# A change to a kernel

A Trainium2 kernel in raw Bass. Each change is traced through the code before it is run; then its result is given, and at the end why.

## The kernel

This version passes the check below. Parts that the changes do not touch are left out, as marked.

~~~python
from contextlib import ExitStack
import concourse.bass as bass
from concourse import mybir
F32 = mybir.dt.float32
F32R = mybir.dt.float32r
BF16 = mybir.dt.bfloat16
ALU = mybir.AluOpType
ACT = mybir.ActivationFunctionType
AX = mybir.AxisListType
RADD = bass.bass_isa.ReduceOp.add
P = 128
D = 256
KD = D // P
HALVES = 2
# ... lines 15 to 27 left out
PAIRS = H1 // 2
WINDOWS = 2 * H1
# ... lines 30 to 37 left out
def build(nc, x, wq0, wk0, wv0, fcT, fcb, wupT, wgateT, wdownT, pack1, bo1, qw, qb, out):
    ctx = ExitStack()
    with ctx:
# ... lines 41 to 106 left out
        memt.close()
        memb = ExitStack()
        BT = [sb(f"BT{i}", [P, CT, 2, P], F32, memb) for i in range(2)]
        MV = [sb(f"MV{i}", [P, CT, 2, P], F32, memb) for i in range(2)]
        memb.close()
        XQ1 = sb("XQ1", [P, CT, D])
        XQ2 = sb("XQ2", [P, CT, D])
        XQ_b = sb("XQ_b", [P, TILES, D], BF16)
        XQT = sb("XQT", [P, TILES, KD, P], BF16)
        OUT = sb("OUT", [P, TILES, D])
        Q_hi = sb("Q_hi", [P, 2, SEQ], F32R)
        Q_lo = sb("Q_lo", [P, 2, SEQ], F32R)
        K_hi = sb("K_hi", [P, 2, SEQ], F32R)
        K_lo = sb("K_lo", [P, 2, SEQ], F32R)
        V_hi = sb("V_hi", [P, TILES, 2 * DH], F32R)
        V_lo = sb("V_lo", [P, TILES, 2 * DH], F32R)
        SM = sb("SM", [P, 2, SEQ])
        PR = sb("PR", [P, CT, SEQ])
        PT_hi = [sb(f"PT_hi{i}", [P, CT, SEQ], F32R) for i in range(2)]
        PT_lo = [sb(f"PT_lo{i}", [P, CT, SEQ], F32R) for i in range(2)]
        memf = ExitStack()
        SIL = sb("SIL", [P, 3, SEQ], F32, memf)
        HID = sb("HID", [P, 3, SEQ], F32, memf)
        HID_hi = sb("HID_hi", [P, 3, SEQ], F32R, memf)
        HID_lo = sb("HID_lo", [P, 3, SEQ], F32R, memf)
        memf.close()
        Z_hi = [sb(f"Z_hi{i}", [P, 2, SEQ], F32R) for i in range(2)]
        Z_lo = [sb(f"Z_lo{i}", [P, 2, SEQ], F32R) for i in range(2)]
        nmax1 = sb("nmax1", [P, CT])
        sum1 = sb("sum1", [P, CT])
        rec1 = sb("rec1", [P, CT])
        xam = sb("xam", [P, TILES])
        xs = sb("xs", [P, TILES])
        xinv = sb("xinv", [P, TILES])
        W_hi = [W_hi0, sb("W_hi1", [P, 3, KD, 2 * DH], F32R)]
        W_lo = [W_lo0, sb("W_lo1", [P, 3, KD, 2 * DH], F32R)]
        WO_hi = [WO_hi0, sb("WO_hi1", [P, 2, D], F32R)]
        WO_lo = [WO_lo0, sb("WO_lo1", [P, 2, D], F32R)]
        bank = [ctx.enter_context(nc.psum_tensor(f"bank{i}", [P, 512], F32)) for i in range(8)]
        ld_x = [sem(f"ld_x{b}") for b in range(HALVES)]
        ld_qk0 = [sem(f"ld_qk0_{h}") for h in range(H0)]
        ld_v0 = [sem(f"ld_v0_{h}") for h in range(H0)]
        ld_fc, ld_bias, ld_qw = sem("ld_fc"), sem("ld_bias"), sem("ld_qw")
        warm_set = sem("warm_set")
        ld_w = [sem(f"ld_w{i}") for i in range(3)]
        ld_pack = sem("ld_pack")
        st_out = sem("st_out")
        table_set = sem("table_set")
        pool_step, consts, masks = sem("pool_step"), sem("consts"), sem("masks")
        ln_stats, ln_aggr, ln_var = sem("ln_stats"), sem("ln_aggr"), sem("ln_var")
        ln_rstd, ln_norm = sem("ln_rstd"), sem("ln_norm")
        xt_psum, xt_hi, xt_lo = sem("xt_psum"), sem("xt_hi"), sem("xt_lo")
        x_biased, x_added = sem("x_biased"), sem("x_added")
        qw_step, qw_diag = sem("qw_step"), sem("qw_diag")
        qw_psum, qw_done = sem("qw_psum"), sem("qw_done")
        pj0_psum, pj0_hi, pj0_done = sem("pj0_psum"), sem("pj0_hi"), sem("pj0_done")
        s0_psum, s0_max, s0_exp = sem("s0_psum"), sem("s0_max"), sem("s0_exp")
        e0_hi, e0_lo, r0 = sem("e0_hi"), sem("e0_lo"), sem("r0")
        o0_psum = sem("o0_psum")
        t_abs, t_sum, t_step, t_neg, t_ready = (sem(n) for n in ("t_abs", "t_sum", "t_step", "t_neg", "t_ready"))
        up_psum, gate_psum, silu_done, prod_done = (sem(n) for n in ("up_psum", "gate_psum", "silu_done", "prod_done"))
        hid_hi, hid_lo, down_done = sem("hid_hi"), sem("hid_lo"), sem("down_done")
        wa_hi, wa_dve, wa_pool = sem("wa_hi"), sem("wa_dve"), sem("wa_pool")
        wb_dve, wb_pool, bv_ready = sem("wb_dve"), sem("wb_pool"), sem("bv_ready")
        pj_psum, pj_hi, pj_lo = sem("pj_psum"), sem("pj_hi"), sem("pj_lo")
        s_psum, s_max, s_exp, s_rec, p_norm = (sem(n) for n in ("s_psum", "s_max", "s_exp", "s_rec", "p_norm"))
        t_psum, pt_hi, t_free = sem("t_psum"), sem("pt_hi"), sem("t_free")
        bt_zero, bt_done = sem("bt_zero"), sem("bt_done")
        moved = [sem(f"moved{i}") for i in range(2)]
        mv_diag, mv_hi, mv_lo = sem("mv_diag"), sem("mv_hi"), sem("mv_lo")
        z_psum, z_hi, z_free = sem("z_psum"), sem("z_hi"), sem("z_free")
        o_psum, o_free = sem("o_psum"), sem("o_free")
        q_absmax, q_scale, q_inv, q_clip, q_round = (
            sem(n) for n in ("q_absmax", "q_scale", "q_inv", "q_clip", "q_round"))
        q_ready, qt_psum, qt_done, y_psum = (sem(n) for n in ("q_ready", "qt_psum", "qt_done", "y_psum"))
        y_scaled, y_weighted = sem("y_scaled"), sem("y_weighted")
        y_product = sem("y_product")
        y_done = sem("y_done")
        block = ctx.enter_context(nc.Block())
        def steps(text):
# ... lines 187 to 196 stand in the diff
        ODD_PE = steps("T0 T1 S0 Q0 T2 T3 S1 S2 K1 A0 S3 V2")
        ODD_ACT = steps("T0 T1 W2 S0 Q0 T2 T3 S1 S2 K1 A0 S3")
# ... lines 199 to 205 stand in the diff
            WINDOWS - 2: steps("T0 T1 S0 S1 O0 S2 T2 T3 S3 O1"),
# ... lines 207 to 214 stand in the diff
            WINDOWS - 2: steps("T0 T1 S0 S1 T2 S2 T3 W2 S3"),
# ... lines 216 to 224 stand in the diff
            WINDOWS - 2: steps("T0 T1 S0 S1 X0 S2 T2 R0 T3 W2 S3 O0 R1 X1 X2 O1"),
            WINDOWS - 1: steps("T0 T1 B0 T2 A0 T3 X3 O0")}
        ORDERS = {"pe": PE_ORDER, "act": ACT_ORDER, "dve": DVE_ORDER}
        HALF_OF = [b for _ in range(PAIRS - 2) for b in range(HALVES)] + [0, 0, 1, 1]
        PAIR_OF = [p for p in range(PAIRS - 2) for _ in range(HALVES)] + [PAIRS - 2, PAIRS - 1] * 2
        FIRST_GROUP = [PAIR_OF.index(p) for p in range(PAIRS)]
        def place(w):
            return PAIR_OF[w // 2], HALF_OF[w // 2], w % 2
        def loads_v(w):
            return w % 2 == 0 and w // 2 + 1 in FIRST_GROUP[1:]
        def loads_o(w):
            return PAIRS - 1 if w == WINDOWS - 6 else PAIR_OF[w // 2 + 1] if loads_v(w) and w < WINDOWS - 8 else 0
        def loads_k(w):
            return w % 2 == 1 and (w + 3) // 2 in FIRST_GROUP[1:]
        def by_dma(w):
            return FIRST_MOVED <= w <= LAST_MOVED
        def moved_windows(w):
            return max(0, min(w, LAST_MOVED + 1) - FIRST_MOVED)
        def turns(w):
            return CT * w - 2 * moved_windows(w)
        def out_part(w, c):
            if w > LAST_MOVED + 2:
                return w // 2 - (w < WINDOWS - 1), c
            if w == LAST_MOVED + 2:
                return w // 2 - 1, c
            return (w - 3) // 2 if w % 2 else (w - 4) // 2, 1 - w % 2
        def window_work(engine, w):
            for kind, c in ORDERS[engine][w]:
                if w <= 2 and kind == "O":
                    continue
                yield kind, c
        def stage_refill(w):
            return 1 if w == 0 else PAIR_OF[w // 2 + 1] + 1 if loads_v(w) and w < WINDOWS - 8 else 0
        LN_BANKS = {0: (0, 1), 1: (0, 1), 2: (0, 1), 3: (0, 1), 4: (0, 1), 5: (6, 7)}
        GF_USES = 2 * H0
        def y_use(s, j):
            return GF_USES + (j if s == 0 else 2 + 6 * (s - 1) + CT + j)
        def v_use(s, m):
            return GF_USES + 2 + 6 * s + m
        def pj0_bank(use):
            return bank[3 + use % 3]
        QUANTISED = ((0, CT), (CT, CT + 2), (CT + 2, TILES))
        Y_BANKS = (1, 0, 1, 0, 2, 1, 3, 0)
        def q_bank(t, n=1):
            k = (0, 1, 6, 4)[t // 2]
            return bank[k][:].bitcast(BF16)[:, t % 2 * D:(t % 2 + n) * D]
        GROUPS = ((0, CT), (CT, CT + 2), (CT + 2, TILES))
        def out_bank(g, r):
            last_groups = {WINDOWS // 2 - 2: 0, WINDOWS // 2 - 1: 5}
            return bank[last_groups.get(g, 7) if r == 1 else 7]
        def split_mm(pe, dst, a_hi, a_lo, b_hi, b_lo, first, last, share=False):
            pe.matmul(dst, a_hi, b_hi, start=first, stop=False, skip_group_check=share)
            pe.matmul(dst, a_hi, b_lo, start=False, stop=False, skip_group_check=share)
            return pe.matmul(dst, a_lo, b_hi, start=False, stop=last, skip_group_check=share)
        def half_cols(b, c=0, n=CT):
            return slice(b * SEQ + c * P, b * SEQ + (c + n) * P)
        @block.sync
        def _(sp):
            for h in range(H0):
                sp.dma_start(Wk_sb[:, KD * h:KD * (h + 1), :],
                             wk0[h].rearrange("(k p) e -> p k e", p=P)).then_inc(ld_qk0[h], 16)
            sp.dma_start(X[:, 0:CT, :], x[0].rearrange("(c p) d -> p c d", p=P)).then_inc(ld_x[0], 16)
            for h in range(H0):
                sp.dma_start(Wv_sb[:, KD * h:KD * (h + 1), :],
                             wv0[h].rearrange("(k p) e -> p k e", p=P)).then_inc(ld_v0[h], 16)
            sp.dma_start(X[:, CT:TILES, :], x[1].rearrange("(c p) d -> p c d", p=P)).then_inc(ld_x[1], 16)
            for dst, row in ((fcb_bc, fcb), (bo_bc, bo1), (qb_bc, qb)):
                sp.dma_start(dst[:], row.rearrange("(a d) -> a d", a=1).to_broadcast([P, D])).then_inc(ld_bias, 16)
            sp.dma_start(qw_sb[:], qw.rearrange("(k p) d -> p k d", p=P)).then_inc(ld_qw, 16)
            for i, w in enumerate((wupT, wgateT)):
                sp.dma_start(wraw[:, i, :].rearrange("p (k e) -> p k e", k=KD),
                             w.rearrange("(k p) e -> p k e", p=P)).then_inc(ld_w[i], 16)
            sp.dma_start(wraw[:, 2, :].rearrange("p (k d) -> p k d", k=ECH),
                         wdownT.rearrange("(k p) d -> p k d", p=P)).then_inc(ld_w[2], 16)
            sp.dma_start(stage[:], pack1[0]).then_inc(ld_pack, 16)
            sp.wait_ge(bt_zero, 1)
            for w in range(FIRST_MOVED, LAST_MOVED + 1):
                sp.wait_ge(bt_done, 2 * moved_windows(w + 1))
                if w >= FIRST_MOVED + 2:
                    sp.wait_ge(mv_lo, 2 * moved_windows(w - 1))
# ... lines 305 to 319 left out
        def _(pe):
# ... lines 321 to 535 left out
            def project_out(g, r):
                p = PAIR_OF[g]
# ... lines 538 to 565 left out
            def window(w):
                p = PAIR_OF[w // 2]
                for kind, c in window_work("pe", w):
# ... lines 569 to 578 left out
                    elif kind == "V":
                        pe.wait_ge(wa_pool, 2 * PAIR_OF[w // 2 + 1] + 2)
# ... lines 581 to 583 left out
                    elif kind in "QK":
                        q = PAIR_OF[w // 2 + 1]
# ... lines 586 to 618 left out
        def _(act):
# ... lines 620 to 778 left out
            def window(w):
                p = PAIR_OF[w // 2]
                for kind, c in window_work("act", w):
# ... lines 782 to 796 left out
                    elif kind in "QK":
                        act.wait_ge(wa_dve, 2 * PAIR_OF[w // 2 + 1] + 1 + c)
# ... lines 799 to 817 left out
        def _(pool):
# ... lines 819 to 893 left out
            def window(w):
                if by_dma(w - 1):
                    moved_low(w - 1)
                if loads_v(w):
                    split_a(PAIR_OF[(w + 2) // 2], 2)
# ... lines 899 to 904 left out
                if loads_k(w):
                    split_a(PAIR_OF[(w + 3) // 2], 1)
# ... lines 907 to 926 left out
        def _(dve):
# ... lines 928 to 1104 left out
            def load_a(p, part):
                raw = stage[:, part * W_COLS:(part + 1) * W_COLS]
                high = W_hi[p % 2][:, part, :, :].rearrange("p k e -> p (k e)")
                low = W_lo[p % 2][:, part, :, :].rearrange("p k e -> p (k e)")
                b0 = 4 * W_COLS + 2 * part
                if part == 0:
                    dve.wait_ge(ld_pack, 16 * p + 16)
                    dve.tensor_scalar(high, raw, -QSCALE, None, ALU.mult).then_inc(wa_hi, 1)
                    dve.tensor_scalar(bqk[p % 2][:, 0:2], stage[:, b0:b0 + 2], -QSCALE, None, ALU.mult)
                    dve.wait_ge(wa_hi, 3 * p + 1)
                    dve.scalar_tensor_tensor(low, raw, -QSCALE, high, ALU.mult, ALU.subtract).then_inc(wa_dve, 1)
                elif part == 1:
                    dve.tensor_copy(high, raw).then_inc(wa_hi, 1)
                    dve.tensor_copy(bqk[p % 2][:, 2:4], stage[:, b0:b0 + 2]).then_inc(wa_dve, 1)
                else:
                    dve.tensor_copy(high, raw).then_inc(wa_hi, 1)
# ... lines 1121 to 1129 left out
            for q in range(FFN_STEPS):
# ... lines 1131 to 1145 left out
                if q in (3, 4, 5):
                    load_a(0, q - 3)
# ... lines 1148 to 1192 left out
                    dve.wait_ge(bt_zero, 1)
                    if w >= FIRST_MOVED + 2:
                        dve.wait_ge(moved[w % 2], MOVES * ((w - FIRST_MOVED) // 2))
                        dve.wait_ge(mv_diag, CT * moved_windows(w - 1))
                dve.transpose(BT[w % 2][:, 0:c + 1, c - 2, :],
                              PR[:, c, 0:(c + 1) * P].rearrange("p (j q) -> p j q", q=P)).then_inc(bt_done, 1)
            def z_low(w):
                p, b, h = place(w)
                g = w // 2
                dve.wait_ge(z_hi, w + 1)
                dve.scalar_tensor_tensor(Z_lo[g % 2][:, h, :], bank[6][:], bv[p % 2][:, h:h + 1], Z_hi[g % 2][:, h, :], ALU.add,
                                         ALU.subtract).then_inc(z_free, 1)
            def z_low_half(r):
                p, b, h = place(WINDOWS - 1)
                g = WINDOWS // 2 - 1
                cols = slice(2 * r * P, 2 * (r + 1) * P)
                dve.wait_ge(z_hi, WINDOWS + r)
                dve.scalar_tensor_tensor(Z_lo[g % 2][:, h, cols], bank[2 + r][:, cols], bv[p % 2][:, h:h + 1],
                                         Z_hi[g % 2][:, h, cols], ALU.add, ALU.subtract).then_inc(z_free, 1)
            def add_out(g, r):
                dve.wait_ge(o_psum, 2 * g + r + 1)
                rows = X[:, CT * HALF_OF[g] + 2 * r:CT * HALF_OF[g] + 2 * r + 2, :].rearrange("p t d -> p (t d)")
                dve.tensor_tensor(rows, out_bank(g, r)[:], rows, ALU.add).then_inc(o_free, 1)
            project_lo(0, 0)
            project_lo(0, 1)
            dve.wait_ge(down_done, FFN_STEPS)
            add_half(1, 1, gdscale[:, 0:1])
            max1(0, 0)
            max1(0, 1)
            project_lo(0, 2)
            ln_statistics(5)
            ln_variance(5)
            project_lo(1, 0)
            max1(0, 2)
            dve.wait_ge(xt_psum, 5)
            ln_normalise(5)
            project_lo(1, 1)
            recip1(0, 0)
            max1(0, 3)
            recip1(0, 1)
            def token_absmax(g):
                t0, t1 = GROUPS[g]
                dve.wait_ge(ln_norm, CT * 6 + t1)
                dve.tensor_reduce(xam[:, t0:t1], XN[:, t0 % CT:t0 % CT + t1 - t0, :], AX.X, ALU.max,
                                  apply_absolute_value=True).then_inc(q_absmax, 1)
            def token_scale(g):
                t0, t1 = GROUPS[g]
                dve.wait_ge(q_absmax, g + 1)
                dve.tensor_scalar(xs[:, t0:t1], xam[:, t0:t1], 1.0 / QMAX, 1e-12, ALU.mult, ALU.max).then_inc(q_scale, 1)
            def token_inverse(g):
                t0, t1 = GROUPS[g]
                dve.wait_ge(q_scale, g + 1)
                dve.reciprocal(xinv[:, t0:t1], xs[:, t0:t1]).then_inc(q_inv, 1)
            def clip_above(g):
                dve.wait_ge(q_inv, g + 1)
                if g == 1:
                    dve.wait_ge(q_round, 1)
                for t in range(*GROUPS[g]):
                    c = t % CT
                    last = dve.tensor_scalar(XQ1[:, c, :], XN[:, c, :], xinv[:, t:t + 1], QMAX, ALU.mult, ALU.min)
                last.then_inc(q_clip, 1)
            def clip_below(g):
                t0, t1 = GROUPS[g]
                c = slice(t0 % CT, t0 % CT + t1 - t0)
                dve.wait_ge(q_clip, g + 1)
                if g == 1:
                    dve.wait_ge(q_ready, CT)
                dve.tensor_scalar(XQ2[:, c, :], XQ1[:, c, :], QMIN, ROUND, ALU.max, ALU.add).then_inc(q_round, 1)
            def dequantise(g):
                for t in range(*GROUPS[g]):
                    dve.wait_ge(y_psum, t + 1)
                    dve.scalar_tensor_tensor(OUT[:, t, :], bank[Y_BANKS[t]][:, 0:D], xs[:, t:t + 1], ws_bc[:],
                                             ALU.mult, ALU.mult).then_inc(y_product, 1)
            def finish(g):
                for t in range(*GROUPS[g]):
                    dve.wait_ge(*((y_weighted, t + 1) if t < CT else (y_product, t + 1 - CT)))
                    dve.wait_ge(x_biased, 2 * TILES + t + 1)
                    dve.tensor_tensor(OUT[:, t, :], OUT[:, t, :], X[:, t, :], ALU.add).then_inc(y_done, 1)
            b0_quantise = (token_absmax, token_scale, token_inverse, clip_above, clip_below)
            def window(w):
                for kind, c in window_work("dve", w):
                    if kind == "T":
                        probs_lo(w, c)
                    elif kind == "S":
                        max1(w + 1, c)
                        if c == 1 and w == 0:
                            load_bv(0)
                            load_b(0)
                        if c == 2 and loads_k(w):
                            load_a(PAIR_OF[(w + 3) // 2], 0)
                    elif kind == "R":
                        recip1(w + 1, c)
                    elif kind == "U":
                        turn_blocks(w + 1 if c == 2 else w, c)
                        if c == 3 and loads_k(w - 1):
                            load_a(PAIR_OF[(w + 2) // 2], 1)
                    elif kind == "A" and w < WINDOWS - 1:
                        z_low(w)
                    elif kind == "A":
                        z_low_half(c)
                    elif kind == "B":
                        z_low(w - 1)
                    elif kind == "O":
                        if w == 3:
                            dve.wait_ge(x_biased, 2 * TILES)
                        add_out(*out_part(w, c))
                    elif kind in "QK":
                        project_lo(w + 2, c)
                    elif kind == "W":
                        if w == 0:
                            layernorm_lo(5, (z_free, o_free))
                        project_lo(w + 1, c)
                        if loads_v(w):
                            load_a(PAIR_OF[w // 2 + 1], 2)
                    elif kind == "L" and c < 2:
                        dve.wait_ge(o_free, WINDOWS - 4 + c)
                        ln_statistics(6, 2 * c, 2 * c + 2)
                    elif kind == "L":
                        ln_variance(6)
                    elif kind == "N":
                        ln_normalise(6, c, c + 1)
                    elif kind == "X":
                        b0_quantise[c](0)
                    if (kind, c) == ("S", 1) and loads_o(w):
                        load_bv(loads_o(w))
                        load_b(loads_o(w))
            for w in range(WINDOWS):
                window(w)
            last_group = WINDOWS // 2 - 1
            dve.wait_ge(o_free, WINDOWS)
            ln_statistics(7, 0, 2)
            ln_variance(7, 0, 2)
            z_low_half(1)
            clip_below(0)
            ln_normalise(7, 0, 2)
            token_absmax(1)
            add_out(last_group, 1)
            token_scale(1)
            dve.wait_ge(o_free, WINDOWS + 1)
            ln_statistics(7, 2, CT)
            token_inverse(1)
            ln_variance(7, 2, CT)
            clip_above(1)
            ln_normalise(7, 2, CT, 1)
            clip_below(1)
            token_absmax(2)
            token_scale(2)
            token_inverse(2)
            clip_above(2)
            clip_below(2)
            finish(0)
            for g in (1, 2):
                dequantise(g)
                finish(g)
def kernel(**inputs):
    import numpy as np
    import concourse.bacc as bacc
    from concourse.bass_utils import run_bass_kernel_spmd
    def arr(name):
        return np.ascontiguousarray(inputs[name])
    def by_pair(w):
        w = w.reshape(PAIRS, 2, KD, P, DH).transpose(0, 3, 2, 1, 4)
        return w.reshape(PAIRS, P, W_COLS)
    wo = arr("L1_attn_W_O").reshape(PAIRS, 2, DH, D).transpose(0, 2, 1, 3).reshape(PAIRS, P, W_COLS)
    biases = [arr(f"L1_attn_b_{n}").reshape(PAIRS, 2, DH).transpose(0, 2, 1) for n in "QKV"]
    pack = np.concatenate([by_pair(arr(f"L1_attn_W_{n}")) for n in "QKV"] + [wo] + biases, axis=2)
    arrays = {
        "x": arr("L0_attn_x"),
        "wq0": arr("L0_attn_Wq"), "wk0": arr("L0_attn_Wk"), "wv0": arr("L0_attn_Wv"),
        "fcT": np.ascontiguousarray(arr("L0_attn_fc_w").T), "fcb": arr("L0_attn_fc_b"),
        "wupT": np.ascontiguousarray(arr("L0_ffn_W_up").T),
        "wgateT": np.ascontiguousarray(arr("L0_ffn_W_gate").T),
        "wdownT": np.ascontiguousarray(arr("L0_ffn_W_down").T),
        "pack1": np.ascontiguousarray(pack), "bo1": arr("L1_attn_b_O"),
        "qw": arr("L1_ffn_weight"), "qb": arr("L1_ffn_bias"),
    }
    nc = bacc.Bacc("TRN2", target_bir_lowering=False, num_devices=1)
    aps = [nc.dram_tensor(n, a.shape, mybir.dt.from_np(a.dtype), kind="ExternalInput").ap() for n, a in arrays.items()]
    out = nc.dram_tensor("out", (HALVES, SEQ, D), F32, kind="ExternalOutput").ap()
    build(nc, *aps, out)
    return run_bass_kernel_spmd(nc, [arrays], core_ids=[0]).results[0]["out"]
~~~

## The check

Each version is built for the chip and then run in the instruction-level simulator with its race detector on. The run must end, and the outputs must be finite and agree with the reference within bounds. A version can fail by a data race, a semaphore race, a deadlock, NaN or inf, wrong values, a read of memory that it has not written, or a refusal by the build. The simulator fills memory that was never written with NaN and refuses most reads of bytes that still belong to an earlier tile.

## Change 1, to the kernel above

~~~diff
--- before.py
+++ after.py
@@ -187,10 +187,10 @@
             return [(step[0], int(step[1])) for step in text.split()]
         FIRST_MOVED, LAST_MOVED = 1, WINDOWS - 7
         STEADY_PE = (steps("T0 T1 S0 O0 S1 Q0 S2 K1 S3 B0 V2"), steps("T0 T1 S0 Q0 S1 O0 S2 K1 S3 B0 V2"))
-        STEADY_ACT = (steps("T0 T1 S0 W2 C2 C3 S1 Q0 D0 D1 S2 D2 D3 K1 B0 S3"),
-                      steps("T0 T1 S0 W2 Q0 C2 C3 S1 D0 D1 S2 D2 D3 K1 B0 S3"))
-        STEADY_DVE = (steps("S0 U3 T0 T1 W2 O0 S1 Q0 S2 R0 K1 S3 B0 R1 U2"),
-                      steps("S0 U3 T0 T1 W2 S1 Q0 O0 S2 R0 K1 S3 B0 R1 U2"))
+        STEADY_ACT = (steps("W2 T0 T1 S0 C2 C3 S1 Q0 D0 D1 S2 D2 D3 K1 B0 S3"),
+                      steps("W2 T0 T1 S0 Q0 C2 C3 S1 D0 D1 S2 D2 D3 K1 B0 S3"))
+        STEADY_DVE = (steps("S0 W2 U3 T0 T1 O0 S1 Q0 S2 R0 K1 S3 B0 R1 U2"),
+                      steps("S0 W2 U3 T0 T1 S1 Q0 O0 S2 R0 K1 S3 B0 R1 U2"))
         EVEN_PE = steps("T0 T1 S0 O0 T2 T3 S1 Q0 S2 O1 K1 A0 S3 V2")
         EVEN_ACT = steps("T0 T1 W2 S0 T2 T3 S1 Q0 S2 K1 A0 S3")
         EVEN_DVE = steps("T0 T1 S0 W2 O0 T2 T3 S1 Q0 S2 O1 R0 K1 S3 A0 R1")
@@ -199,7 +199,7 @@
         PE_ORDER = {w: STEADY_PE[w % 2] for w in range(2, LAST_MOVED + 1)} | {
             0: steps("T0 T1 S0 T2 T3 S1 Q0 S2 K1 A0 S3 V2"),
             1: steps("T0 T1 S0 S1 Q0 S2 K1 S3 V2"),
-            WINDOWS - 6: steps("T0 T1 S0 O0 S1 T2 Q0 S2 T3 K1 S3 B0 V2 A0"),
+            WINDOWS - 6: steps("T0 T1 S0 O0 S1 T2 T3 Q0 S2 K1 B0 S3 V2 A0"),
             WINDOWS - 5: EVEN_PE,
             WINDOWS - 4: EVEN_PE,
             WINDOWS - 3: ODD_PE,
@@ -207,8 +207,8 @@
             WINDOWS - 1: steps("T0 T1 B0 T2 A0 T3 O0 A1 O1 I0 I1")}
         ACT_ORDER = {w: STEADY_ACT[w % 2] for w in range(2, LAST_MOVED + 1)} | {
             0: EVEN_ACT,
-            1: steps("T0 T1 W2 S0 S1 Q0 D0 D1 S2 D2 D3 K1 S3"),
-            WINDOWS - 6: steps("T0 T1 W2 S0 C2 C3 S1 T2 Q0 S2 T3 K1 S3 B0 A0"),
+            1: steps("W2 T0 T1 S0 S1 Q0 D0 D1 S2 D2 D3 K1 S3"),
+            WINDOWS - 6: steps("W2 T0 T1 S0 C2 C3 S1 T2 Q0 S2 T3 K1 B0 S3 A0"),
             WINDOWS - 5: EVEN_ACT,
             WINDOWS - 4: EVEN_ACT,
             WINDOWS - 3: ODD_ACT,
@@ -216,9 +216,9 @@
             WINDOWS - 1: steps("T0 T1 B0 T2 A0 T3 A1 X0 I0 I1")}
         DVE_ORDER = {w: STEADY_DVE[w % 2] for w in range(2, LAST_MOVED)} | {
             0: steps("T0 T1 S0 W2 T2 T3 S1 Q0 S2 R0 K1 S3 A0 R1 U2"),
-            1: steps("S0 U3 T0 T1 W2 S1 Q0 S2 R0 K1 S3 R1 U2"),
-            LAST_MOVED: steps("S0 U3 T0 T1 W2 S1 Q0 O0 S2 R0 K1 S3 B0 R1"),
-            WINDOWS - 6: steps("T0 T1 S0 W2 O0 S1 T2 Q0 S2 T3 R0 K1 S3 B0 R1 A0"),
+            1: steps("S0 W2 U3 T0 T1 S1 Q0 S2 R0 K1 S3 R1 U2"),
+            LAST_MOVED: steps("S0 W2 U3 T0 T1 S1 Q0 O0 S2 R0 K1 S3 B0 R1"),
+            WINDOWS - 6: steps("S0 W2 T0 T1 O0 S1 T2 Q0 S2 T3 R0 K1 B0 S3 R1 A0"),
             WINDOWS - 5: EVEN_DVE,
             WINDOWS - 4: steps("T0 T1 S0 W2 O0 T2 T3 S1 L0 Q0 S2 O1 L1 R0 K1 S3 A0 R1 L2"),
             WINDOWS - 3: steps("T0 T1 S0 W2 N0 Q0 T2 T3 S1 N1 S2 R0 K1 N2 S3 A0 R1 N3"),
~~~

### Trace

1. The diff, in order.
 - STEADY_ACT: `W2` moves from after `S0` to the head of both lists. It touches the V projection's PSUM reader and `pj_hi`.
 - STEADY_DVE: `W2` moves from after `U3 T0 T1` to between `S0` and `U3`. It touches `project_lo(w + 1, 2)`, `load_a(..., 2)`, W_hi, the stage buffer and `wa_hi`.
 - PE WINDOWS-6: `T3` moves ahead of `Q0 S2`, and `B0` ahead of `S3 V2`.
 - ACT window 1: `W2` goes to the head.
 - ACT WINDOWS-6: `W2` goes to the head, and `B0` ahead of `S3`.
 - DVE window 1 and LAST_MOVED: `W2` goes ahead of `U3`.
 - DVE WINDOWS-6: `S0 W2` go ahead of `T0 T1`, and `B0` ahead of `S3`.

2. First question: can `W2` at the head of ACT deadlock? DVE's `W` branch calls `project_lo(w + 1, c)` and its `QK` branch calls `project_lo(w + 2, c)`. So `W2` of window w finishes the V projection for w+1, which PE issued as `V2` at the end of window w-1. For w=2 the producer is the `V2` that ends PE window 1, `T0 T1 S0 S1 Q0 S2 K1 S3 V2`. PE does that before any item of window 2. ACT finished `S3` of window 1 before reaching the new `W2`, so `V2` needs nothing that ACT still has to issue behind it, as far as the printed lists show.

3. Does the projection count change? `W2` crosses T, S, U and C items but neither `Q0` nor `K1`. A cumulative pj count therefore keeps its order. The bodies of `project_lo` and the ACT projection code are left out.

4. Next, what else the moved DVE `W2` carries:
 `if loads_v(w): load_a(PAIR_OF[w // 2 + 1], 2)`.
 `U3` carries its own load too:
 `if c == 3 and loads_k(w - 1): load_a(PAIR_OF[(w + 2) // 2], 1)`.
 The two predicates must be compared. `loads_v(w)` holds for even w when w//2+1 is in FIRST_GROUP[1:]. `loads_k(w-1)` holds for even w when (w+2)//2 is in FIRST_GROUP[1:]. These are the same number, so both loads fall in the same window and name the same pair.

5. H1 stands in omitted lines, so 8 is taken as an example. Then PAIRS=4, WINDOWS=16 and PAIR_OF = 0,0,1,1,2,3,2,3. FIRST_GROUP is [0,2,4,5]. `loads_v` holds at w=2, 6, 8 and `loads_k` at w=1, 5, 7. LAST_MOVED is 9, so windows 2, 6 and 8 all use STEADY_DVE[0]. For a larger H1 window 2 still has this shape.

6. Window 2 by hand, pair p=1. In window 1, `S2` runs `load_a(1, 0)`, which raises `wa_hi` from 3 to 4. Before the change, window 2 ran `U3`, then `load_a(1, 1)` with `wa_hi` to 5, then `W2`, then `load_a(1, 2)` with `wa_hi` to 6. After the change `W2` runs first. Part 2 is written and `wa_hi` becomes 5, then `U3` writes part 1 and `wa_hi` becomes 6. Both branches increment the same semaphore:
 `dve.tensor_copy(high, raw).then_inc(wa_hi, 1)`.
 The value 5 used to mean that the K weights' high half was in W_hi[1][:, 1]. It now means that the V weights' high half was in W_hi[1][:, 2].

7. Who waits on this count? In `load_a` the wait for part 0 is `dve.wait_ge(wa_hi, 3 * p + 1)`, so the convention is three per pair in part order. It is still met by part 0 itself, since S2 of window 1 is unmoved. The other reader is Pool: `if loads_k(w): split_a(PAIR_OF[(w + 3) // 2], 1)` in window 1, then `if loads_v(w): split_a(PAIR_OF[(w + 2) // 2], 2)` in window 2. Pool therefore treats part 1 before part 2. The body of `split_a` is left out. It makes the low half, which needs the high half from DVE. A single cumulative wait for part 1 in the old order would be `wa_hi` at 3p+2, here 5.

8. Could another semaphore order Pool's part 1 behind DVE's copy? `wa_dve` is incremented in part 1 after the `bqk` copy, but ACT uses it for the projection biases: `act.wait_ge(wa_dve, 2 * PAIR_OF[w // 2 + 1] + 1 + c)`. The high copies of parts 1 and 2 have only `wa_hi` as their own increment. On `wa_hi`, Pool's part 1 could be safe only if it waited for the full 3p+3, which nothing printed suggests. With the threshold 3p+2, Pool reads W_hi[1][:, 1, :, :] as soon as DVE has finished part 2.

9. Does DVE's own order cover it? Between `W2` and the part 1 copy stands `turn_blocks(w, 3)`, with a transpose. That delays DVE's write of part 1 while Pool is free to go. The engines run on their own instruction streams and meet only through semaphores, as the Trainium skill's architecture page states. DVE's copy into W_hi part 1 and Pool's read of those bytes are thus unordered. The read would find pair p-2's or unwritten bytes; for p=1, `W_hi1` part 1 has not been filled by an earlier pair.

10. The swap is not confined to window 2. In windows 6 and 8 the buffers are W_hi[0] and W_hi[1] with old weights, and the same reading of one count arises. Window 1 has `U3` and `W2` swapped as well, but `loads_v(1)` is false because w is odd, so no load swaps there. LAST_MOVED is odd and closes the same way.

11. WINDOWS-6: PE gets `T2 T3 Q0`, ACT and DVE keep `T2 Q0 S2 T3`. PE's `T3` comes earlier on the producer only. The transposed bank's reuse would need T1's evacuation, which ACT and DVE both do earlier. `B0` ahead of `S3` is changed alike on all three engines, and PE has `B0` before `S3`. `loads_v(WINDOWS-6)` is false in the example (10//2+1 = 6), and there is no `U3`. No cycle appears, though the banks stand in omitted lines.

12. Weighing: the projection moves keep their order. The fault that stands out is `load_a(p, 2)` overtaking `load_a(p, 1)` on the shared count `wa_hi`. Both increments come from DVE in queue order, so it is no semaphore race by itself. The expected outcome is Pool's low split of the K weights reading W_hi while DVE has yet to write it, reported as a data race. Stale or NaN weights would follow behind it. The residual doubt is the threshold inside `split_a`.

Verdict before the run: it fails with a data race (chance of passing: 10 in 100).

### Result

The version failed with a data race.

~~~text
RaceCondition: Single-core race (core 0)
READ(W_hi1) without proper synchronization with prior op WRITE(W_hi1) which is DVE instruction #304, but this READ is only synchronized with DVE instructions through #302.
Prior Instruction I-6957 : DVE TensorCopy out=[dt.float32r@W_hi1_set+512:[[1536, 128], [1, 512]]] in=[dt.float32@stage_set+512:[[2054, 128], [1, 512]]]  update:S[wa_hi]++1
Current Instruction I-6019 :  PL TensorTensor wait:S[wa_hi]>=5 out=[dt.float32r@W_lo1_set+512:[[1536, 128], [1, 512]]] in=[dt.float32@stage_set+512:[[2054, 128], [1, 512]], dt.float32r@W_hi1_set+512:[[1536, 128], [1, 512]]] op=AluOpType.subtract  update:S[wa_pool]++1
~~~

## Trying a fix

Steps 6 to 9 found it: Pool's `S[wa_hi]>=5` is met by part 2's copy, while DVE #304 writes W_hi1 columns 512 onward, part 1, behind #302. Part 2 must follow part 1; loading both at `U3` keeps `W2` early.

~~~diff
--- before.py
+++ after.py
@@ -1287,4 +1287,5 @@
                         if c == 3 and loads_k(w - 1):
                             load_a(PAIR_OF[(w + 2) // 2], 1)
+                            load_a(PAIR_OF[(w + 2) // 2], 2)
                     elif kind == "A" and w < WINDOWS - 1:
                         z_low(w)
@@ -1303,6 +1304,4 @@
                             layernorm_lo(5, (z_free, o_free))
                         project_lo(w + 1, c)
-                        if loads_v(w):
-                            load_a(PAIR_OF[w // 2 + 1], 2)
                     elif kind == "L" and c < 2:
                         dve.wait_ge(o_free, WINDOWS - 4 + c)
~~~

Both predicates select the same windows and pair, and each such window has `U3`, so every load still happens once and `wa_hi` again counts part 1 before part 2. Both copies still follow `turn_blocks` and the moved `W2`, and `load_b` still comes later at `S1`. No count or space total changes. The risk left is a fault in omitted bank or Pool code, perhaps at WINDOWS - 6, that the race hid. Chance of passing: 83 in 100.

The patched version passed the check.

The pass bears out the cause and this placement, though the version was not run on a chip. The patch cures the fault. "Both copies still follow `turn_blocks`" holds of the patched version, but "still" is loose for part 2: in the failing version its copy ran in `W2`, ahead of `U3`. That early part 2 load is given up, while the early `W2` projection stays. Change 1 put a loading `W2` before a loading `U3` only in `STEADY_DVE[0]`. The threshold of Pool's part 2 wait, and what keeps the part 2 copy off earlier reads of its buffer, stand in left-out lines; for these the patch rests on the pass.

## Why change 1 failed

The rule comes from the code: `wa_hi` is one cumulative count, three per pair, and its values name parts only while DVE loads them in the order 0, 1, 2. Before the change, `U3` standing before `W2` kept that order.

A chip would be harmed (not run): the skill's architecture page says engines run in parallel and meet only through semaphores. Pool could form the K low half from bytes that DVE has not yet written.

The trace in hindsight. The trace's forecast was right. Step 6 decided it: value 5 changes meaning in window 2, which steps 7 to 9 carry to Pool. The message confirms the left-out threshold, 3·1+2 = 5, so the doubt kept in steps 7, 8 and 12 is settled.

Step 1 is loose at "`B0` ahead of `S3 V2`": the old PE list was `S3 B0 V2`, so `B0` already preceded `V2` and passed only `S3`. Step 3 is wrong that `W2` crosses C items: on ACT `C2 C3` stood behind `W2` before and after, and `W2` passes only `T0 T1 S0` there, or `T0 T1` in WINDOWS-6 and window 1 where `S0` already followed it. That it crosses neither `Q0` nor `K1` still holds.

Step 5 took H1 = 8 as an example. Its lists recount correctly, but H1 is not printed. Windows 6 and 8 in step 10 rest on it. Steps 2, 3 and 11 rested on left-out bodies and banks. The patched version keeps those reordered lists and passed, so no second fault appeared there.

To carry over. When items of an order list are swapped, expand each into the loads its branch also runs. If two of them increment one cumulative semaphore, check that every waited value is still reached only after the writes that its waiter needs.
